# Attention: own-key probability gather moved to ScalarE per head group, mask building moved ahead of use, softmax shift seeded before the reduction

A Trainium2 kernel in raw Bass, reviewed for correctness before it was run.

## The reference

~~~python
import numpy as np
import jax
import jax.numpy as jnp
def _softmax(x, axis=-1):
    return jax.nn.softmax(x, axis=axis)
def _gelu(x):
    return jax.nn.gelu(x, approximate=True)
def _silu(x):
    return jax.nn.silu(x)
def _sigmoid(x):
    return jax.nn.sigmoid(x)
def _layernorm(x, axis=-1, eps=1e-05):
    m = jnp.mean(x, axis=axis, keepdims=True)
    v = jnp.var(x, axis=axis, keepdims=True)
    return (x - m) / jnp.sqrt(v + eps)
def _scatter_add(tgt, idx, src, axis=0):
    return tgt.at[idx].add(src)
def _segment_sum(src, seg, n):
    return jax.ops.segment_sum(src, seg, n)
kernel_name = 'mk_cond_resid_d4_seqx_r8_d177d1'
def setup_inputs(seed: int=0):
    np.random.seed(seed)
    _w = jnp.asarray
    def _rec_inputs():
        import jax
        import jax.numpy as jnp
        _rk = jax.random.key(seed)
        x = -0.000125 + 0.9999 * jax.random.normal(jax.random.fold_in(_rk, 1), (64, 32, 512), jnp.float32)
        _lenS = 32 - jax.random.randint(jax.random.fold_in(_rk, 7), (64,), 0, max(1, 32 // 4) + 1, jnp.int32)
        _lenS2 = 32 - jax.random.randint(jax.random.fold_in(_rk, 8), (64,), 0, max(1, 32 // 4) + 1, jnp.int32)
        itok_B_3_7 = jax.random.randint(jax.random.fold_in(_rk, 11), (64,), 3, 8, jnp.int32)
        itok_B_1_7 = jax.random.randint(jax.random.fold_in(_rk, 12), (64,), 1, 8, jnp.int32)
        itok_B_0_23 = jax.random.randint(jax.random.fold_in(_rk, 13), (64,), 0, 24, jnp.int32)
        itok_Bx16_0_63 = jax.random.randint(jax.random.fold_in(_rk, 14), (64, 16), 0, 64, jnp.int32)
        itok_B_207_1644 = jax.random.randint(jax.random.fold_in(_rk, 15), (64,), 207, 1645, jnp.int32)
        return (x, itok_B_3_7, itok_B_1_7, itok_B_0_23, itok_Bx16_0_63, itok_B_207_1644)
    x, itok_B_3_7, itok_B_1_7, itok_B_0_23, itok_Bx16_0_63, itok_B_207_1644 = _rec_inputs()
    def _L0_cond_setup():
        import jax, jax.numpy as jnp
        import numpy as np
        MAX_LORAS, OUT, IN = (8, 512, 512)
        B, S = (4, 256)
        key = jax.random.key(seed)
        k1, k2, k3 = jax.random.split(key, 3)
        x = jax.random.normal(k1, (B, S, IN), dtype=jnp.float32)
        weight = jax.random.normal(k2, (MAX_LORAS, OUT, IN), dtype=jnp.float32) * 0.02
        adapter_ids = jax.random.randint(k3, (B,), 0, MAX_LORAS, dtype=jnp.int32)
        return {'x': x, 'weight': weight, 'adapter_ids': adapter_ids}
    _L0_cond_all = _L0_cond_setup()
    _L0_cond_in = {k: v for k, v in _L0_cond_all.items() if k in ('weight',)}
    del _L0_cond_all
    def _L1_cond_setup():
        import jax, jax.numpy as jnp
        import numpy as np
        B, S, D_IN, D_OUT = (4, 256, 512, 512)
        N_ADAPTERS, MAX_RANK = (8, 16)
        key = jax.random.key(seed)
        ks = jax.random.split(key, 7)
        x = jax.random.normal(ks[0], (B, S, D_IN), dtype=jnp.float32)
        weight = jax.random.normal(ks[1], (D_OUT, D_IN), dtype=jnp.float32) * (1.0 / np.sqrt(D_IN))
        bias = jax.random.normal(ks[2], (D_OUT,), dtype=jnp.float32) * 0.01
        lora_a_weights = jax.random.normal(ks[3], (N_ADAPTERS, MAX_RANK, D_IN), dtype=jnp.float32) * (1.0 / np.sqrt(D_IN))
        lora_b_weights = jax.random.normal(ks[4], (N_ADAPTERS, D_OUT, MAX_RANK), dtype=jnp.float32) * 0.02
        scaling_factors = jax.random.uniform(ks[5], (N_ADAPTERS,), dtype=jnp.float32, minval=0.5, maxval=2.0)
        adapter_id = jax.random.randint(ks[6], (B,), 0, N_ADAPTERS, dtype=jnp.int64)
        return {'x': x, 'weight': weight, 'bias': bias, 'lora_a_weights': lora_a_weights, 'lora_b_weights': lora_b_weights, 'scaling_factors': scaling_factors, 'adapter_id': adapter_id}
    _L1_cond_all = _L1_cond_setup()
    _L1_cond_in = {k: v for k, v in _L1_cond_all.items() if k in ('weight', 'bias', 'lora_a_weights', 'lora_b_weights', 'scaling_factors')}
    del _L1_cond_all
    def _L2_cond_setup():
        import jax, jax.numpy as jnp
        import numpy as np
        R = 16
        ALPHA = 32
        SCALING = ALPHA / R
        SLOTS = 32
        IN_F = 512
        OUT_F = 512
        B, T = (8, 128)
        key = jax.random.key(seed)
        k1, k2, k3, k4, k5, k6 = jax.random.split(key, 6)
        x = jax.random.normal(k1, (B, T, IN_F), dtype=jnp.float32)
        adapter_mapping = jax.random.randint(k2, (B,), 0, SLOTS, dtype=jnp.int32)
        W = jax.random.normal(k3, (OUT_F, IN_F), dtype=jnp.float32) * 0.02
        b = jax.random.normal(k4, (OUT_F,), dtype=jnp.float32) * 0.02
        lora_As = jax.random.normal(k5, (SLOTS, IN_F, R), dtype=jnp.float32) * 0.02
        lora_Bs = jax.random.normal(k6, (SLOTS, R, OUT_F), dtype=jnp.float32) * 0.02
        return {'x': x, 'adapter_mapping': adapter_mapping, 'W': W, 'b': b, 'lora_As': lora_As, 'lora_Bs': lora_Bs}
    _L2_cond_all = _L2_cond_setup()
    _L2_cond_in = {k: v for k, v in _L2_cond_all.items() if k in ('W', 'b', 'lora_As', 'lora_Bs')}
    del _L2_cond_all
    def _L3_cond_setup():
        import jax, jax.numpy as jnp
        import numpy as np
        B, S, HID = (4, 128, 512)
        D, HQ, HK = (128, 32, 8)
        PAGES, PSIZE, NPP = (64, 32, 16)
        THETA = 10000.0
        EPS = 1e-06
        SCALE = 1.0 / float(np.sqrt(D))
        def _rmsnorm(t, w):
            var = jnp.mean(t * t, axis=-1, keepdims=True)
            return t * jax.lax.rsqrt(var + EPS) * w
        def _rope(t, pos):
            inv_freq = 1.0 / THETA ** (jnp.arange(0, D, 2, dtype=jnp.float32) / D)
            freqs = pos[..., None].astype(jnp.float32) * inv_freq
            cos = jnp.cos(freqs)[:, :, None, :]
            sin = jnp.sin(freqs)[:, :, None, :]
            t1, t2 = (t[..., :D // 2], t[..., D // 2:])
            return jnp.concatenate([t1 * cos - t2 * sin, t2 * cos + t1 * sin], axis=-1)
        key = jax.random.key(seed)
        ks = jax.random.split(key, 10)
        x = jax.random.normal(ks[0], (B, S, HID), jnp.float32)
        Wq = jax.random.normal(ks[1], (HQ * D, HID), jnp.float32) * 0.02
        Wk = jax.random.normal(ks[2], (HK * D, HID), jnp.float32) * 0.02
        Wv = jax.random.normal(ks[3], (HK * D, HID), jnp.float32) * 0.02
        Wo = jax.random.normal(ks[4], (HID, HQ * D), jnp.float32) * 0.02
        q_norm_w = jax.random.uniform(ks[5], (D,), jnp.float32)
        k_norm_w = jax.random.uniform(ks[6], (D,), jnp.float32)
        k_cache = jax.random.normal(ks[7], (PAGES, PSIZE, HK, D), jnp.float32)
        v_cache = jax.random.normal(ks[8], (PAGES, PSIZE, HK, D), jnp.float32)
        block_table = jnp.arange(B * NPP, dtype=jnp.int32).reshape(B, NPP)
        cache_seqlens = jax.random.randint(ks[9], (B,), 0, 475).astype(jnp.int32)
        return dict(x=x, Wq=Wq, Wk=Wk, Wv=Wv, Wo=Wo, q_norm_w=q_norm_w, k_norm_w=k_norm_w, k_cache=k_cache, v_cache=v_cache, block_table=block_table, cache_seqlens=cache_seqlens)
    _L3_cond_all = _L3_cond_setup()
    _L3_cond_in = {k: v for k, v in _L3_cond_all.items() if k in ('Wq', 'Wk', 'Wv', 'Wo', 'q_norm_w', 'k_norm_w', 'k_cache', 'v_cache')}
    del _L3_cond_all
    return {'x': x, 'itok_B_3_7': itok_B_3_7, 'itok_B_1_7': itok_B_1_7, 'itok_B_0_23': itok_B_0_23, 'itok_Bx16_0_63': itok_Bx16_0_63, 'itok_B_207_1644': itok_B_207_1644, 'L0_cond_weight': _L0_cond_in['weight'], 'L1_cond_weight': _L1_cond_in['weight'], 'L1_cond_bias': _L1_cond_in['bias'], 'L1_cond_lora_a_weights': _L1_cond_in['lora_a_weights'], 'L1_cond_lora_b_weights': _L1_cond_in['lora_b_weights'], 'L1_cond_scaling_factors': _L1_cond_in['scaling_factors'], 'L2_cond_W': _L2_cond_in['W'], 'L2_cond_b': _L2_cond_in['b'], 'L2_cond_lora_As': _L2_cond_in['lora_As'], 'L2_cond_lora_Bs': _L2_cond_in['lora_Bs'], 'L3_cond_Wq': _L3_cond_in['Wq'], 'L3_cond_Wk': _L3_cond_in['Wk'], 'L3_cond_Wv': _L3_cond_in['Wv'], 'L3_cond_Wo': _L3_cond_in['Wo'], 'L3_cond_q_norm_w': _L3_cond_in['q_norm_w'], 'L3_cond_k_norm_w': _L3_cond_in['k_norm_w'], 'L3_cond_k_cache': _L3_cond_in['k_cache'], 'L3_cond_v_cache': _L3_cond_in['v_cache']}
def reference(x, itok_B_3_7, itok_B_1_7, itok_B_0_23, itok_Bx16_0_63, itok_B_207_1644, L0_cond_weight, L1_cond_weight, L1_cond_bias, L1_cond_lora_a_weights, L1_cond_lora_b_weights, L1_cond_scaling_factors, L2_cond_W, L2_cond_b, L2_cond_lora_As, L2_cond_lora_Bs, L3_cond_Wq, L3_cond_Wk, L3_cond_Wv, L3_cond_Wo, L3_cond_q_norm_w, L3_cond_k_norm_w, L3_cond_k_cache, L3_cond_v_cache):
    import jax
    import jax.numpy as jnp
    def _L0_cond_ref(x, weight, adapter_ids):
        import jax, jax.numpy as jnp
        import numpy as np
        MAX_LORAS, OUT, IN = (8, 512, 512)
        B, S = (4, 256)
        w = weight[adapter_ids]
        return jnp.einsum('bsi,boi->bso', x, w)
    def _L1_cond_ref(x, weight, bias, lora_a_weights, lora_b_weights, scaling_factors, adapter_id):
        import jax, jax.numpy as jnp
        import numpy as np
        B, S, D_IN, D_OUT = (4, 256, 512, 512)
        N_ADAPTERS, MAX_RANK = (8, 16)
        base = jnp.einsum('bsi,oi->bso', x, weight) + bias
        a_sel = lora_a_weights[adapter_id]
        b_sel = lora_b_weights[adapter_id]
        scale = scaling_factors[adapter_id]
        low = jnp.einsum('bsi,bri->bsr', x, a_sel)
        delta = jnp.einsum('bsr,bor->bso', low, b_sel)
        return base + scale[:, None, None] * delta
    def _L2_cond_ref(x, adapter_mapping, W, b, lora_As, lora_Bs):
        import jax, jax.numpy as jnp
        import numpy as np
        R = 16
        ALPHA = 32
        SCALING = ALPHA / R
        SLOTS = 32
        IN_F = 512
        OUT_F = 512
        B, T = (8, 128)
        base_out = jnp.einsum('bti,oi->bto', x, W) + b
        A = lora_As[adapter_mapping]
        Bm = lora_Bs[adapter_mapping]
        lora_h = jnp.einsum('bti,bir->btr', x, A)
        lora_out = jnp.einsum('btr,bro->bto', lora_h, Bm)
        return base_out + lora_out * SCALING
    def _L3_cond_ref(x, Wq, Wk, Wv, Wo, q_norm_w, k_norm_w, k_cache, v_cache, block_table, cache_seqlens):
        import jax, jax.numpy as jnp
        import numpy as np
        B, S, HID = (4, 128, 512)
        D, HQ, HK = (128, 32, 8)
        PAGES, PSIZE, NPP = (64, 32, 16)
        THETA = 10000.0
        EPS = 1e-06
        SCALE = 1.0 / float(np.sqrt(D))
        def _rmsnorm(t, w):
            var = jnp.mean(t * t, axis=-1, keepdims=True)
            return t * jax.lax.rsqrt(var + EPS) * w
        def _rope(t, pos):
            inv_freq = 1.0 / THETA ** (jnp.arange(0, D, 2, dtype=jnp.float32) / D)
            freqs = pos[..., None].astype(jnp.float32) * inv_freq
            cos = jnp.cos(freqs)[:, :, None, :]
            sin = jnp.sin(freqs)[:, :, None, :]
            t1, t2 = (t[..., :D // 2], t[..., D // 2:])
            return jnp.concatenate([t1 * cos - t2 * sin, t2 * cos + t1 * sin], axis=-1)
        bsz, seqlen, _ = x.shape
        q = jnp.einsum('bsd,ed->bse', x, Wq).reshape(bsz, seqlen, HQ, D)
        k = jnp.einsum('bsd,ed->bse', x, Wk).reshape(bsz, seqlen, HK, D)
        v = jnp.einsum('bsd,ed->bse', x, Wv).reshape(bsz, seqlen, HK, D)
        q = _rmsnorm(q, q_norm_w)
        k = _rmsnorm(k, k_norm_w)
        pos = cache_seqlens[:, None] + jnp.arange(seqlen)[None, :]
        q = _rope(q, pos)
        k = _rope(k, pos)
        L = NPP * PSIZE
        kc = k_cache[block_table].reshape(bsz, L, HK, D)
        vc = v_cache[block_table].reshape(bsz, L, HK, D)
        k_all = jnp.concatenate([kc, k], axis=1)
        v_all = jnp.concatenate([vc, v], axis=1)
        valid_c = jnp.arange(L)[None, :] < cache_seqlens[:, None]
        valid = jnp.concatenate([valid_c, jnp.ones((bsz, seqlen), dtype=bool)], axis=1)
        rep = HQ // HK
        k_all = jnp.repeat(k_all, rep, axis=2)
        v_all = jnp.repeat(v_all, rep, axis=2)
        scores = jnp.einsum('bqhd,bkhd->bhqk', q, k_all) * SCALE
        scores = jnp.where(valid[:, None, None, :], scores, -1e+30)
        probs = jax.nn.softmax(scores, axis=-1)
        o = jnp.einsum('bhqk,bkhd->bqhd', probs, v_all)
        o = o.reshape(bsz, seqlen, HQ * D)
        return jnp.einsum('bse,de->bsd', o, Wo)
    x = x + _L0_cond_ref(x, L0_cond_weight, itok_B_3_7)
    x = x + _L1_cond_ref(x, L1_cond_weight, L1_cond_bias, L1_cond_lora_a_weights, L1_cond_lora_b_weights, L1_cond_scaling_factors, itok_B_1_7)
    x = x + _L2_cond_ref(x, itok_B_0_23, L2_cond_W, L2_cond_b, L2_cond_lora_As, L2_cond_lora_Bs)
    x = x + _L3_cond_ref(x, L3_cond_Wq, L3_cond_Wk, L3_cond_Wv, L3_cond_Wo, L3_cond_q_norm_w, L3_cond_k_norm_w, L3_cond_k_cache, L3_cond_v_cache, itok_Bx16_0_63, itok_B_207_1644)
    return x
_drawn_inputs = setup_inputs
def setup_inputs(seed=0):
    import zlib
    import numpy as np
    out = dict(_drawn_inputs(seed))
    spreads = {}
    factors = {'L1_cond_bias': 8.0,
     'L2_cond_b': 5.437,
     'L3_cond_Wk': 31.878,
     'L3_cond_Wv': 43.034,
     'L3_cond_q_norm_w': 4.447,
     'L3_cond_k_norm_w': 38.097,
     'L3_cond_k_cache': 8.0,
     'L3_cond_v_cache': 8.0}
    for name, (base, spread) in spreads.items():
        noise = np.random.default_rng([zlib.crc32(name.encode()), seed]).standard_normal(out[name].shape)
        drawn = base * np.exp(spread * noise) if base else spread * noise
        out[name] = jnp.asarray(drawn.astype(out[name].dtype))
    for name, factor in factors.items():
        out[name] = (out[name] * factor).astype(out[name].dtype)
    return out
~~~

## The kernel before

This version passed the check below.

Parts that the change does not touch are left out, as marked.

~~~python
import math
from collections import namedtuple
from contextlib import ExitStack
import numpy as np
import concourse.bass as bass
from concourse import mybir
fp32 = mybir.dt.float32
fp32r = mybir.dt.float32r
i32 = mybir.dt.int32
ALU = mybir.AluOpType
ACT = mybir.ActivationFunctionType
AX = mybir.AxisListType
P = 128
NSEQ, SEQ, D = 64, 32, 512
TOK = NSEQ * SEQ
NT = TOK // P
SPT = P // SEQ
KC = D // P
NAD0 = 8
NAD1, NAD2, RANK = 8, 32, 16
DH, HQ, HK = 128, 32, 8
REP = HQ // HK
NPAGE, PSIZE, NPP = 64, 32, 16
NKEY = NPP * PSIZE
NALL = NKEY + SEQ
EPS = 1e-6
SM_SCALE = 1.0 / float(np.sqrt(DH))
MASKED = -1e30
def f32(ap):
    return ap.bitcast(fp32)
class Mem:
    def __init__(self, nc, ctx, tag):
        self.nc, self.ctx, self.tag = nc, ctx, tag
    def sb(self, name, shape, dt=fp32):
        return self.ctx.enter_context(self.nc.sbuf_tensor(f"{self.tag}_{name}", shape, dt))
    def ps(self, name, shape):
        return self.ctx.enter_context(self.nc.psum_tensor(f"{self.tag}_{name}", shape, fp32))
    def sem(self, name):
        return self.ctx.enter_context(self.nc.semaphore(f"{self.tag}_{name}"))
# ... lines 40 to 73 left out
SLOTS = NT0 * SPT
XB = 4
XSEQ = NSEQ + XB * SPT
# ... lines 77 to 90 left out
def layer0(nc, y_stored_pool, x_in, ids, const, w, x_out):
    STAGES = 4
    BY_ACT, BY_POOL = (0, 1), (2, 3)
    with ExitStack() as ctx:
# ... lines 95 to 150 left out
        with nc.Block(no_gpsimd_drain=True) as block:
# ... lines 152 to 191 left out
            def _(act):
                def split_w_hi(a):
                    act.wait_ge(w_loaded[a % STAGES], 16 * (a // STAGES + 1))
                    act.activation(w_hi[:, a, :, :], w_stage[:, a % STAGES, :, :], ACT.Copy).then_inc(w_hi_done, 1)
                def split_hi(t, p):
                    act.wait_ge(xt_done, t + 1)
                    if later(t, 2):
                        act.wait_ge(mm_done, t - 1)
                    act.activation(xt_hi[:, p, :, :], ps_t[:, p, :, :], ACT.Copy).then_inc(hi_done, 1)
                for t in range(2):
                    split_w_hi(t)
# ... lines 203 to 213 left out
            def _(dve):
# ... lines 215 to 223 left out
                def sort():
                    A, Q = NAD0, NSEQ // SPT
# ... lines 226 to 334 left out
def lora_layers(nc, x_in, i, x_out):
    ROWS = (NAD1 * RANK, SPT * RANK)
    with ExitStack() as ctx:
# ... lines 338 to 385 left out
        with nc.Block(no_gpsimd_drain=True) as block:
# ... lines 387 to 442 left out
            def _(act):
                def split_hi(l, t):
                    act.wait_ge(xt_done[l], t + 1)
                    if later(t, 1):
                        act.wait_ge(mm_done[l], t)
                    act.activation(xt_hi[:, l, :, :], ps_t[:, l, :, :], ACT.Copy).then_inc(hi_done[l], 1)
                def low_hi_part(l, t):
                    act.wait_ge(masked[l], t + 1)
                    act.activation(low_hi[l][:, :], low[l][:, :], ACT.Copy).then_inc(low_hi_done[l], 1)
                def adapters_hi(t):
                    act.wait_ge(ab_loaded, 16 * 2 * SPT * (t + 1))
                    if later(t, 1):
                        act.wait_ge(mm_done[1], t)
                    act.activation(a_hi[1][:, :, :].rearrange("p k (s r) -> p s k r", s=SPT), a2_in[:, :, :, :], ACT.Copy)
                    act.activation(b_hi[1][:, :], b2_in[:, :], ACT.Copy).then_inc(ab_hi_done, 1)
                for n, (buf, hi, _, _) in enumerate(weights):
                    act.wait_ge(weights_loaded[n], 16)
                    act.activation(hi, buf, ACT.Copy).then_inc(weights_hi, 1)
                    if n == 0:
                        split_hi(0, 0)
# ... lines 463 to 590 left out
STEPS = 2 * NT
NB = W3 // 2
ALL_STEPS = STEPS * (NB - 1)
FIRST_BYTES = 72256
AFTER_TAIL = 98304
TWO_PI = 2 * np.pi
PI_HI = 6.28125
PI_MID = round((TWO_PI - PI_HI) * 2 ** 21) / 2 ** 21
PI_LO = TWO_PI - PI_HI - PI_MID
ROUND = 1.5 * 2.0 ** 23
PI_MAX = float(np.float32(3.1415925))
def qkv(nc, m, place, both, ahead, x_in, w_all, lens, inv_freq, step_pos, norm_w, q_t, k_t, v_own):
    H = DH // 2
    XB = 4
    LAG = 4
    HI_STEP = {2 + 3 * k: k for k in range(KC)}
    LO_STEP = {3 + 3 * k: k for k in range(KC)}
# ... lines 608 to 712 left out
    def scalar(act):
        def split_hi(g, c, n, k):
# ... lines 715 to 717 left out
            elif later(g, 4):
                act.wait_ge(mm_done, NT * (g - 3))
            act.activation(w_hi[:, c, k, :], w_stage[:, c, k, :], ACT.Copy).then_inc(w_hi_done, 1)
        def x_hi(t):
            act.wait_ge(xt_done, t + 1)
            act.activation(xt_hi[:, :, t * P:(t + 1) * P], ps_t[t % 2], ACT.Copy).then_inc(xhi_done, 1)
        x_hi(0)
        for k in range(KC):
# ... lines 726 to 738 left out
        def normalise(n, j, which):
# ... lines 740 to 743 left out
            for h in range(4):
                last = act.activation(normed[:, p, h, :], ps_y[j % 4][:, h, :], ACT.Copy,
                                      scale=inv_rms[:, p, h:h + 1])
            last.then_inc(normed_ready, 1)
        def evacuate(n, j, which, stores):
# ... lines 749 to 752 left out
            act.activation(out_t[:, p, :, :, :], ps_t[p].rearrange("p h (s q) -> p s h q", s=SPT),
                           ACT.Copy).then_inc(out_ready, 1)
        def copy_v(j):
            act.wait_ge(v_mm_done, j + 1)
            if j >= 2:
                act.wait_ge(v_stored[j % 2], 16 * (j // 2))
            act.activation(v_sb[:, j % 2, :], ps_y[j % 4].rearrange("p h d -> p (h d)"), ACT.Copy)\
               .then_inc(v_ready, 1)
        def pair(b):
# ... lines 762 to 932 left out
                        pe.wait_ge(v_ready, STEPS - 3 + j)
                    else:
                        pe.wait_ge(normed_ready, n - 3)
                    multiply(j, v_mm_done if values else mm_done)
                if not values and is_step(b, j, LAG):
                    turn(*step_before(b, j, LAG))
                if is_last(b):
                    ahead.tensor(pe, j)
        chunk_pairs(pe, pair)
    return Programs(sync, gpsimd, scalar, vector, tensor)
UNITS = 2 * HK
OG = 4
PPP, PIECES, PIECE_Q, PIECE_OWN = 4, 6, 3, 5
EARLY = 6
HI_AT = [(5,), (2,), (3,), (4,), (), (), (0,), (1,)]
LO_AT = [(1,), (5,), (2,), (3,), (4,), (), (), (0,)]
EARLY_PIECES = HI_AT[6] + HI_AT[7]
LATE_PIECES = sum(HI_AT[:EARLY], ())
PIECE_TURN = {c: n + 1 for n, c in enumerate(EARLY_PIECES + LATE_PIECES)}
CACHED = [c for c in range(PIECES) if c not in (PIECE_Q, PIECE_OWN)]
HALF = NALL // 2
NB_P = OG
PAGES_AHEAD = ({2: 0, 4: 1, 6: 2, 8: 4}, {28: 0, 29: 1, 30: 2, 31: 4})
PIECES_AHEAD = {13: 0, 16: 1, 23: 5, 25: 2, 27: 3, 29: 4}
FIRST_HI = [(0, 1), (5,), (2,), (3,), (4,), ()]
FIRST_LO = [(0,), (1,), (5,), (2,), (3,), (4,), ()]
def pages_of(c):
    return (NPP, 1) if c == PIECE_OWN else ((c if c < PIECE_Q else c - 1) * PPP, PPP)
def attention(nc, m, place, both, pool_sems, k_pages, v_pages, table, lens, key_at, q_t, k_own, v_own, o_t, inv_t):
    first, rest = place
    ident, step_sb = both.ident, both.step
    ps_s, ps_pt, ps_o = both.ps_s, both.ps_pt, both.ps_o
    table_sb, key_sb = first.sb("table", [P, NSEQ * NPP], i32), first.sb("key_at", [P, NKEY])
    lens_sb, lens_f = first.sb("lens", [P, NSEQ], i32), first.sb("lens_f", [P, NSEQ])
    row_sb = first.sb("row", [P, NSEQ * NPP // PPP], i32)
    rows_now = first.sb("rows_now", [P, 2, NPP // PPP], i32)
    def keys_and_queries(at, p):
        return (at.sb(f"k_raw{p}", [P, NPP + 1, HK * PSIZE]), at.sb(f"q_raw{p}", [P, HK * P]),
                at.sb(f"k_hi{p}", [P, HK, NALL], fp32r), at.sb(f"q_hi{p}", [P, HK, P], fp32r),
                at.sb(f"q_lo{p}", [P, HK, P], fp32r), at.sb(f"k_lo{p}", [P, HK, NALL], fp32r))
    k_raw, q_raw, k_hi, q_hi, q_lo, k_lo = zip(keys_and_queries(first, 0), keys_and_queries(rest, 1))
    v0, vo0 = rest.sb("v0", [P, NPP // PPP, HK * DH]), rest.sb("vo0", [P, HK // OG, OG, DH])
    mask, prob = rest.sb("mask", [P, 2, NALL]), rest.sb("prob", [P, NB_P, NALL])
    shift, total, inv_q = rest.sb("shift", [P, NB_P]), rest.sb("total", [P, 2, HK]), rest.sb("inv_q", [P, 2, HK])
    rest.reach(AFTER_TAIL)
    o_sb, pt_sb = rest.sb("o", [P, 2, HK, P]), rest.sb("pt", [P, OG, NKEY // P, P])
    p_own, pto_sb, inv_sb = rest.sb("p_own", [P, 2, OG, SEQ]), rest.sb("pto", [P, 2, P]), rest.sb("inv", [HK, 2, P])
    vo_sb = [vo0, rest.sb("vo1", [P, HK // OG, OG, DH])]
    v_sb = [v0, rest.sb("v1", [P, NPP // PPP, HK * DH])]
    zeroed = m.sem("zeroed")
    small_loaded, lens_and_masks = m.sem("small_loaded"), m.sem("lens_and_masks")
    q_loaded, own_k_loaded, own_v_loaded, o_stored, inv_stored = pool_sems
    k_loaded = [m.sems(f"k_loaded{p}_", PIECE_Q) + [q_loaded[p]] + m.sems(f"k_loaded{p}__", 1) + [own_k_loaded[p]]
                for p in range(2)]
    v_loaded, rows_ready, rows_copied = m.sems("v_loaded", 2), m.sem("rows_ready"), m.sem("rows_copied")
    hi_done, lo_done = m.sem("hi_done"), m.sem("lo_done")
    s_done = m.sem("s_done")
    masked = m.sem("masked")
    exp_done, gathered, inverted = m.sem("exp_done"), m.sem("gathered"), m.sem("inverted")
    t_done, own_t_done = m.sem("t_done"), m.sem("own_t_done")
    pt_ready, pto_ready = m.sem("pt_ready"), m.sem("pto_ready")
    pv_done = m.sem("pv_done")
    o_ready, inv_ready = m.sem("o_ready"), m.sem("inv_ready")
    def piece(c, p):
        if c == PIECE_Q:
            return q_raw[p][:, :], *(b[p][:, :, :].rearrange("p h q -> p (h q)") for b in (q_hi, q_lo))
        at, n = pages_of(c)
        return (k_raw[p][:, at:at + n, :].rearrange("p n (h k) -> p n h k", h=HK),
                *(b[p][:, :, at * PSIZE:(at + n) * PSIZE].rearrange("p h (n k) -> p n h k", n=n) for b in (k_hi, k_lo)))
    def group_before(i, j, n):
        g = j // OG - n
        return (i, g) if g >= 0 else (i - 1, g + UNITS // OG)
    def spare(half, rows):
        return ps_s[0:rows, 0, half, D - P:D]
    def load_pages(sp, s, p, c):
        first_page, n = pages_of(c)
        pages = nc.values_load_multi_w_load_instructions(
            table_sb[0:1, bass.ds(s * NPP + first_page, n)], engines=[mybir.EngineType.SP], min_val=0,
            max_val=NPAGE - 1, skip_runtime_bounds_check_because="block tables name pages")[1]
        for at, page in enumerate(pages):
            sp.dma_start(k_raw[p][:, first_page + at, :], k_pages[bass.ds(page, 1)]).then_inc(k_loaded[p][c], 16)
    def sync_ahead(sp, j):
        if j == 0:
            sp.dma_start(table_sb[:, :], table).then_inc(small_loaded, 16)
            sp.dma_start(lens_sb[:, :], lens).then_inc(small_loaded, 16)
            sp.dma_start(key_sb[:, :], key_at).then_inc(small_loaded, 16)
        if j == 2:
            sp.wait_ge(small_loaded, 48)
        if j in PAGES_AHEAD[0]:
            load_pages(sp, 0, 0, PAGES_AHEAD[0][j])
        if j in PAGES_AHEAD[1]:
            sp.wait_ge(both.mm_done, ALL_STEPS)
            load_pages(sp, 1, 1, PAGES_AHEAD[1][j])
    def hi_part(act, s, turn, p, c):
        raw, hi, _ = piece(c, p)
        act.wait_ge(k_loaded[p][c], 16 * (1 if c == PIECE_Q else pages_of(c)[1]) * turn)
        if later(s, 2):
            act.wait_ge(s_done, HK * (s - 1))
        act.activation(hi, raw, ACT.Copy).then_inc(hi_done, 1)
    def lo_part(dve, s, p, c):
        raw, hi, lo = piece(c, p)
        dve.wait_ge(hi_done, PIECES * s + PIECE_TURN[c])
        dve.tensor_tensor(lo, raw, f32(hi), ALU.subtract).then_inc(lo_done, 1)
    def exponential(act, u, j):
        b = j % NB_P
        act.wait_ge(masked, u + 1)
        act.activation(prob[:, b, :], prob[:, b, :], ACT.Exp, bias=shift[:, b:b + 1], scale=-1.0,
                       accum_out=total[:, j // HK, j % HK:j % HK + 1]).then_inc(exp_done, 1)
    def scalar_ahead(act, j):
        if j in PIECES_AHEAD:
            hi_part(act, 0, 1, 0, PIECES_AHEAD[j])
        if j == STEPS + 1:
            exponential(act, 0, 0)
    row_f = k_raw[0][:, NPP, :]
    def make_mask(dve, s, p):
        dve.tensor_scalar(mask[:, p, 0:NKEY], key_sb[:, :], lens_f[:, bass.ds(s, 1)], MASKED,
                          ALU.is_ge, ALU.mult).then_inc(lens_and_masks, 1)
        dve.wait_ge(lens_and_masks, s + 2)
    def mask_and_max(dve, u, j):
        b = j % NB_P
        dve.tensor_tensor_reduce(
            out=prob[:, b, :].rearrange("p (a n) -> p a n", a=2), in0=ps_s[:, j % 2, :, 0:HALF],
            in1=mask[:, j // HK, :].rearrange("p (a n) -> p a n", a=2), scale=-SM_SCALE, scalar=3e38, op0=ALU.add, op1=ALU.min,
            accum_out=shift[:, b:b + 1]).then_inc(masked, 1)
    def vector_ahead(dve, j):
        if j == 4:
            dve.wait_ge(small_loaded, 48)
            dve.tensor_copy(lens_f[:, :], lens_sb[:, :]).then_inc(lens_and_masks, 1)
        if 4 <= j < 4 + PPP:
            at = slice((j - 4) * PSIZE, (j - 3) * PSIZE)
            dve.tensor_copy(row_f[at, :], table_sb[at, :].rearrange("p (n m) -> p n m", m=PPP)[:, :, j - 4])\
               .then_inc(rows_ready, 1)
        if j == 4 + PPP:
            dve.wait_ge(rows_ready, PPP)
            dve.tensor_scalar(row_f, row_f, float(PSIZE), step_sb[:, 0:1], ALU.mult, ALU.add).then_inc(rows_ready, 1)
        if j == 5 + PPP:
            dve.wait_ge(rows_ready, PPP + 1)
            dve.tensor_copy(row_sb[:, :], row_f).then_inc(rows_ready, 1)
        if j - 1 in PIECES_AHEAD:
            lo_part(dve, 0, 0, PIECES_AHEAD[j - 1])
        if j == STEPS:
            dve.wait_ge(lens_and_masks, 1)
            dve.wait_ge(zeroed, 1)
            make_mask(dve, 0, 0)
            dve.wait_ge(s_done, 1)
            mask_and_max(dve, 0, 0)
    def scores(pe, i, u, j):
        p, h = j // HK, j % HK
        if h == 0:
            pe.wait_ge(lo_done, PIECES * (2 * i + p + 1))
        if later(u, 2):
            pe.wait_ge(masked, u - 1)
        if j % OG == 2 and later(u, OG + 2):
            pe.wait_ge(pto_ready, UNITS // OG * i + j // OG)
        if h == 2 and later(u, HK + 2):
            pe.wait_ge(inv_ready, 2 * i + p)
        for half in range(2):
            keys = slice(half * HALF, (half + 1) * HALF)
            mm = three_pass(pe, ps_s[:, j % 2, half, 0:HALF], q_hi[p][:, h, :], q_lo[p][:, h, :],
                            k_hi[p][:, h, keys], k_lo[p][:, h, keys], True, True)
        mm.then_inc(s_done, 1)
    def tensor_ahead(pe, j):
        if j == STEPS - 1:
            scores(pe, 0, 0, 0)
        if j == STEPS:
            pe.wait_ge(both.normed_ready, ALL_STEPS - 2)
            scores(pe, 0, 1, 1)
    def sync(sp):
        def load_k(s, p):
            for c in PIECE_TURN:
                if c in CACHED:
                    if later(s, 2):
                        sp.wait_ge(lo_done, PIECES * (s - 2) + PIECE_TURN[c])
                    load_pages(sp, s, p, c)
        def pair(i, last):
            if not last:
                for p in range(2):
                    load_k(2 * i + 2 + p, p)
        in_pairs(sp, NSEQ // 2, pair)
    def gpsimd(pool):
        def load_q(s, p):
            if later(s, 2):
                pool.wait_ge(lo_done, PIECES * (s - 2) + PIECE_TURN[PIECE_Q])
            pool.dma_start(q_raw[p][:, :], q_t[bass.ds(s, 1)].rearrange("s d g x -> s d (g x)"))\
                .then_inc(k_loaded[p][PIECE_Q], 16)
        def load_own_k(s, p):
            if later(s, 2):
                pool.wait_ge(lo_done, PIECES * (s - 2) + PIECE_TURN[PIECE_OWN])
            pool.dma_start(k_raw[p][:, NPP, :], k_own[bass.ds(s, 1)]).then_inc(k_loaded[p][PIECE_OWN], 16)
        def load_own_v(s, p):
            if later(s, 2):
                pool.wait_ge(pv_done, HK * (s - 1))
            rows = v_own[bass.ds(s * SEQ, SEQ), :].rearrange("k (g u d) -> k g u d", g=HK // OG, u=OG)
            for u in range(OG):
                if u == 1:
                    pool.tensor_copy(rows_now[:, p, :], row_sb[:, bass.ds(s * (NPP // PPP), NPP // PPP)])\
                        .then_inc(rows_copied, 1)
                    pool.wait_ge(rows_copied, s + 1)
                pool.dma_start(vo_sb[p][u * SEQ:(u + 1) * SEQ, :, u, :], rows[:, :, u, :])\
                    .then_inc(own_v_loaded[p], 16)
        def load_v(s, p):
            for c in range(NPP // PPP):
                pool.indirect_dma_start(
                    v_sb[p][:, c, :], None, v_pages.rearrange("n k x -> (n k) x"),
                    bass.IndirectOffsetOnAxis(ap=rows_now[:, p, c:c + 1], axis=0)).then_inc(v_loaded[p], 16)
        def store(s, p):
            pool.wait_ge(o_ready, (HK // OG) * (s + 1))
            pool.dma_start(o_t[bass.ds(s, 1)], o_sb[:, p, :, :].rearrange("p h q -> p (h q)"))\
                .then_inc(o_stored[p], 16)
            pool.wait_ge(inv_ready, s + 1)
            pool.dma_start(inv_t[bass.ds(s, 1)].rearrange("s (h q) -> (s h) q", h=HK), inv_sb[:, p, :])\
                .then_inc(inv_stored[p], 16)
        for p in range(2):
            pool.wait_ge(both.stored[p], 16 * (STEPS // 2) * (NB - 2))
        load_q(0, 0)
        pool.wait_ge(both.stored[0], 16 * ((STEPS // 2) * (NB - 2) + NT // 2 + 1))
        pool.wait_ge(rows_ready, PPP + 2)
        load_own_k(0, 0)
        for p in range(2):
            pool.wait_ge(both.v_stored[p], 16 * STEPS // 2)
        pool.wait_ge(both.mm_done, ALL_STEPS)
        pool.memset(mask[:, :, NKEY:NALL], 0.0).then_inc(zeroed, 1)
        load_q(1, 1)
        load_own_k(1, 1)
        pool.memset(vo_sb[0][:, :, :, :], 0.0).then_inc(zeroed, 1)
        pool.wait_ge(zeroed, 2)
        load_own_v(0, 0)
        load_v(0, 0)
        for p in range(2):
            pool.wait_ge(both.stored[p], 16 * ALL_STEPS // 2)
        pool.memset(vo_sb[1][:, :, :, :], 0.0).then_inc(zeroed, 1)
        pool.wait_ge(zeroed, 3)
        def pair(i, last):
            for p in range(2):
                s = 2 * i + p
                if not last:
                    load_q(s + 2, p)
                    load_own_k(s + 2, p)
                if not (last and p):
                    load_own_v(s + 1, 1 - p)
                    load_v(s + 1, 1 - p)
                if later(s, 1):
                    store(s - 1, 1 - p)
        in_pairs(pool, NSEQ // 2, pair)
        store(NSEQ - 1, 1)
        for p in range(2):
            pool.wait_ge(o_stored[p], 16 * NSEQ // 2)
            pool.wait_ge(inv_stored[p], 16 * NSEQ // 2)
    def scalar(act):
        def copy_pt(u, j):
            act.wait_ge(t_done, u + 1)
            if later(u, OG):
                act.wait_ge(pv_done, u - OG + 1)
            act.activation(pt_sb[:, j % OG, :, :], ps_pt[:, j % 2, :, :], ACT.Copy).then_inc(pt_ready, 1)
        exponential(act, 1, 1)
        def pair(i, last):
            for j in range(UNITS):
                u = UNITS * i + j
                if not (last and j >= UNITS - 2):
                    exponential(act, u + 2, (j + 2) % UNITS)
                if not later(u, EARLY):
                    for c in FIRST_HI[j]:
                        hi_part(act, 1, 1, 1, c)
                elif not (last and j >= EARLY):
                    ahead = j // HK + (2 if j % HK >= EARLY else 1)
                    for c in HI_AT[j % HK]:
                        hi_part(act, 2 * i + ahead, i + ahead // 2 + 1, ahead % 2, c)
                copy_pt(u, j)
        in_pairs(act, NSEQ // 2, pair)
    def vector(dve):
        def wait_for_scores(s, u, j):
            if j % HK == 0:
                make_mask(dve, s, j // HK)
            dve.wait_ge(s_done, u + 1)
            if later(u, NB_P):
                dve.wait_ge(t_done, u - NB_P + 1)
        def gather(u, j):
            dve.wait_ge(exp_done, u + 1)
            dve.tensor_copy(p_own[:, j // OG % 2, j % OG, :], prob[:, j % NB_P, NKEY:NALL]).then_inc(gathered, 1)
        def copy_own(i, g):
            dve.wait_ge(own_t_done, UNITS // OG * i + g + 1)
            if later(i, 1) or g >= 2:
                dve.wait_ge(pv_done, UNITS * i + OG * (g - 1))
            dve.tensor_copy(pto_sb[:, g % 2, :], spare(1, P)).then_inc(pto_ready, 1)
        def invert(i, p):
            dve.wait_ge(exp_done, UNITS * i + HK * (p + 1))
            dve.reciprocal(inv_q[:, p, :], total[:, p, :]).then_inc(inverted, 1)
        def copy_inv(i, p):
            dve.wait_ge(own_t_done, UNITS // OG * i + HK // OG * (p + 1))
            if later(i, 1):
                dve.wait_ge(inv_stored[p], 16 * i)
            dve.tensor_copy(inv_sb[:, p, :], spare(0, HK)).then_inc(inv_ready, 1)
        def copy_o(i, g):
            p = g // 2
            dve.wait_ge(pv_done, UNITS * i + OG * (g + 1))
            if later(i, 1):
                dve.wait_ge(o_stored[p], 16 * i)
            dve.tensor_copy(o_sb[:, p, (g % 2) * OG:(g % 2 + 1) * OG, :], ps_o[:, g % 2, :, :])\
               .then_inc(o_ready, 1)
        dve.wait_ge(s_done, 2)
        gather(0, 0)
        mask_and_max(dve, 1, 1)
        def pair(i, last):
            for j in range(UNITS):
                u, s, p = UNITS * i + j, 2 * i + j // HK, j // HK
                if not (last and j >= UNITS - 2):
                    wait_for_scores(2 * i + (j + 2) // HK, u + 2, (j + 2) % UNITS)
                if not (last and j >= UNITS - 1):
                    gather(u + 1, (j + 1) % UNITS)
                if not (last and j >= UNITS - 2):
                    mask_and_max(dve, u + 2, (j + 2) % UNITS)
                if j % HK == HK - 2:
                    invert(i, p)
                if j % OG == 3:
                    copy_own(i, j // OG)
                if j % HK == HK - 1:
                    copy_inv(i, p)
                if not later(u, HK - 1):
                    for c in FIRST_LO[j]:
                        lo_part(dve, 1, 1, c)
                elif not (last and j >= HK - 1):
                    ahead = 2 if j % HK == HK - 1 else 1
                    for c in LO_AT[j % HK]:
                        lo_part(dve, s + ahead, (p + ahead) % 2, c)
                if j % OG == 1 and later(u, 2 * OG):
                    copy_o(*group_before(i, j, 2))
            if last:
                copy_o(i, UNITS // OG - 2)
                copy_o(i, UNITS // OG - 1)
        in_pairs(dve, NSEQ // 2, pair)
    def tensor(pe):
        def transpose(u, j):
            pe.wait_ge(exp_done, u + 1)
            if later(u, 2):
                pe.wait_ge(pt_ready, u - 1)
            for c in range(NKEY // P):
                mm = pe.transpose(ps_pt[:, j % 2, c, :], prob[:, j % NB_P, c * P:(c + 1) * P], ident[:, :])
            mm.then_inc(t_done, 1)
        def transpose_own(i, u, j, last):
            p, g = j // HK, j // OG
            if not (last and j == UNITS - 1):
                pe.wait_ge(masked, u + 2)
            pe.wait_ge(gathered, u + 1)
            mm = pe.transpose(spare(1, P), p_own[:, g % 2, :, :].rearrange("p u k -> p (u k)"), ident[:, :])
            if j % HK == HK - 1:
                pe.wait_ge(inverted, 2 * i + p + 1)
                mm = pe.transpose(spare(0, HK), inv_q[:, p, :], ident[:, :])
            mm.then_inc(own_t_done, 1)
        def outputs(i, u, j):
            p, h, g = j // HK, j % HK, j // OG
            if h == 0:
                pe.wait_ge(v_loaded[p], 16 * (NPP // PPP) * (i + 1))
                pe.wait_ge(own_v_loaded[p], 16 * OG * (i + 1))
            if j % OG == 0 and later(u, 2 * OG):
                pe.wait_ge(o_ready, (UNITS // OG) * i + g - 1)
            pe.wait_ge(pt_ready, u + 1)
            if not later(u, 1):
                pe.wait_ge(both.out_ready, ALL_STEPS)
            out = ps_o[:, g % 2, j % OG, :]
            for c in range(NKEY // P):
                pe.matmul(out, v_sb[p][:, c, h * DH:(h + 1) * DH], pt_sb[:, j % OG, c, :],
                          start=(c == 0), stop=False)
            pe.wait_ge(pto_ready, UNITS // OG * i + g + 1)
            pe.matmul(out, vo_sb[p][:, g % 2, j % OG, :], pto_sb[:, g % 2, :],
                      start=False, stop=True).then_inc(pv_done, 1)
        pe.wait_ge(both.normed_ready, ALL_STEPS)
        def pair(i, last):
            for j in range(UNITS):
                u = UNITS * i + j
                if not (last and j >= UNITS - 2):
                    scores(pe, i + (j + 2) // UNITS, u + 2, (j + 2) % UNITS)
                if j % OG == OG - 1:
                    transpose_own(i, u, j, last)
                if j >= OG:
                    outputs(i, u - OG, j - OG)
                elif later(u, OG):
                    outputs(i - 1, u - OG, UNITS - OG + j)
                transpose(u, j)
            if last:
                for j in range(UNITS - OG, UNITS):
                    outputs(i, UNITS * i + j, j)
        in_pairs(pe, NSEQ // 2, pair)
    return Ahead(sync_ahead, scalar_ahead, vector_ahead, tensor_ahead), Programs(sync, gpsimd, scalar, vector, tensor)
def qkv_and_attention(nc, pool_sems, x_in, w_all, lens_tok, inv_freq, step_pos, norm_w, k_pages, v_pages, table, lens, key_at,
                      q_t, k_own, v_own, o_t, inv_t):
    base = -(-nc.sbuf_base // 32) * 32
    with ExitStack() as ctx:
        m = Mem(nc, ctx, "both")
        shared = Region(nc, "both", base + FIRST_BYTES)
        ident, step = shared.sb("ident", [P, P]), shared.sb("step", [P, 1])
        ps_s, ps_pt, ps_o = m.ps("ps_s", [P, 2, 2, D]), m.ps("ps_pt", [P, 2, NKEY // P, P]), m.ps("ps_o", [P, 2, OG, P])
        ps_y = [ps_s[:, 1, n, :].rearrange("p (h d) -> p h d", h=4) for n in range(2)] + [ps_pt[:, n, :, :] for n in range(2)]
        ps_t = [ps_o[:, n, :, :] for n in range(2)]
        both = Both(ident, m.sem("ident_ready"), step, ps_s, ps_pt, ps_o, ps_y, ps_t, m.sem("mm_done"), m.sem("normed_ready"),
                    m.sem("rotated_ready"), m.sem("out_ready"), m.sems("stored", 2), m.sems("v_stored", 2))
        place = lambda tag: (Region(nc, tag, base), Region(nc, tag, shared.at))
        ahead, att = attention(nc, Mem(nc, ctx, "att"), place("att"), both, pool_sems, k_pages, v_pages, table, lens, key_at,
                               q_t, k_own.rearrange("s d c x -> s d (c x)"), v_own, o_t, inv_t)
        proj = qkv(nc, Mem(nc, ctx, "qkv"), place("qkv"), both, ahead, x_in, w_all, lens_tok, inv_freq, step_pos, norm_w,
                   q_t, k_own, v_own)
        with nc.Block(no_gpsimd_drain=True) as block:
            @block.sync
            def _(sp):
                proj.sync(sp)
                att.sync(sp)
            @block.gpsimd
            def _(pool):
                proj.gpsimd(pool)
                att.gpsimd(pool)
            @block.scalar
            def _(act):
                proj.scalar(act)
                att.scalar(act)
            @block.vector
            def _(dve):
                proj.vector(dve)
                att.vector(dve)
            @block.tensor
            def _(pe):
                proj.tensor(pe)
                att.tensor(pe)
def output_projection(nc, x_in, o_t, inv_t, w, x_out):
    HH = HQ // 2
    WG = 4
    GROUPS, STAGES = HQ // WG, 2
    with ExitStack() as ctx:
        m = Mem(nc, ctx, "out")
        w_stage = m.sb("w_stage", [P, STAGES, WG, D])
        w_hi, w_lo = m.sb("w_hi", [P, HQ, D], fp32r), m.sb("w_lo", [P, HQ, D], fp32r)
        o_sb = m.sb("o", [P, 2, SPT, HH, SEQ])
        inv_sb = m.sb("inv", [P, SPT, HH * SEQ])
        oh_sb, ol_sb = m.sb("o_hi", [P, 2, HH, P], fp32r), m.sb("o_lo", [P, 2, HH, P], fp32r)
        x_sb, y_sb = m.sb("x", [P, D]), m.sb("y", [P, D])
        ps_y = m.ps("ps_y", [P, 2, D])
        w_loaded = m.sems("w_loaded", STAGES)
        w_hi_done, w_split = m.sem("w_hi_done"), m.sem("w_split")
        o_loaded, x_loaded = m.sems("o_loaded", 2), m.sem("x_loaded")
        inv_loaded, scaled = m.sem("inv_loaded"), m.sem("scaled")
        hi_done, split_done = m.sem("hi_done"), m.sem("split_done")
        half_done = m.sem("half_done")
        y_ready, y_stored = m.sem("y_ready"), m.sem("y_stored")
        with nc.Block(no_gpsimd_drain=True) as block:
            @block.sync
            def _(sp):
                def load_o(t, half):
                    sp.dma_start(o_sb[:, half, :, :, :].rearrange("p s h q -> p s (h q)"),
                                 o_t[bass.ds(t * SPT, SPT), :, half * HH * SEQ:(half + 1) * HH * SEQ]
                                 .rearrange("s d n -> d s n")).then_inc(o_loaded[half], 16)
                def load_inv(t, half):
                    sp.dma_start(inv_sb[:, :, :],
                                 inv_t[bass.ds(t * SPT, SPT), half * HH * SEQ:(half + 1) * HH * SEQ]
                                 .unsqueeze(0).to_broadcast([P, SPT, HH * SEQ])).then_inc(inv_loaded, 16)
                def load_w(g):
                    if g >= STAGES:
                        sp.wait_ge(w_split, g - STAGES + 1)
                    sp.dma_start(w_stage[:, g % STAGES, :, :], w[g]).then_inc(w_loaded[g % STAGES], 16)
                for half in range(2):
                    load_o(0, half)
                    if half:
                        sp.wait_ge(scaled, 1)
# ... lines 1393 to 1412 left out
            def _(act):
                def split_w_hi(g):
                    act.wait_ge(w_loaded[g % STAGES], 16 * (g // STAGES + 1))
                    act.activation(w_hi[:, g * WG:(g + 1) * WG, :], w_stage[:, g % STAGES, :, :], ACT.Copy)\
                       .then_inc(w_hi_done, 1)
                def split_hi(n, t, p):
# ... lines 1419 to 1421 left out
                    act.activation(oh_sb[:, p, :, :].rearrange("p h (s q) -> p s h q", s=SPT),
                                   o_sb[:, p, :, :, :], ACT.Copy).then_inc(hi_done, 1)
                for g in range(GROUPS):
                    if g % (GROUPS // 2) == 0:
# ... lines 1426 to 1488 left out
def conditioned_stack(nc, i, out):
    def scratch(name, shape):
        return nc.dram_tensor(name, shape, fp32, kind="Internal").ap()
# ... lines 1492 to 1504 left out
def laid_out(a):
# ... lines 1506 to 1511 left out
    return {
# ... lines 1513 to 1537 left out
        "lens_all": everywhere(lens),
        "key_at": everywhere(np.arange(NKEY).astype(np.float32)),
        "wo": a["L3_cond_Wo"].T.reshape(8, HQ // 8, DH, D).transpose(0, 2, 1, 3),
    }
def kernel(**inputs):
# ... lines 1543 to 1547 left out
    aps = {name[3:]: nc.dram_tensor(name, v.shape, mybir.dt.from_np(v.dtype), kind="ExternalInput").ap()
           for name, v in arrays.items()}
    out = nc.dram_tensor("out", (TOK, D), fp32, kind="ExternalOutput").ap()
# ... lines 1551 to 1554 left out
~~~

## The change

The change takes work and stalls off VectorE in the attention loop. ScalarE now copies the own-key columns of four units into `p_own` with one activation per group, in place of one VectorE copy per unit. The next sequence's mask is built several units before it is needed, so its completion wait no longer falls directly after the instruction. Each `shift` column is set to 3e38 before the min-reduction that fills it.

~~~diff
--- before.py
+++ after.py
@@ -1046,11 +1046,11 @@
     row_f = k_raw[0][:, NPP, :]
     def make_mask(dve, s, p):
         dve.tensor_scalar(mask[:, p, 0:NKEY], key_sb[:, :], lens_f[:, bass.ds(s, 1)], MASKED,
                           ALU.is_ge, ALU.mult).then_inc(lens_and_masks, 1)
-        dve.wait_ge(lens_and_masks, s + 2)
     def mask_and_max(dve, u, j):
         b = j % NB_P
+        dve.memset(shift[:, b:b + 1], 3e38)
         dve.tensor_tensor_reduce(
             out=prob[:, b, :].rearrange("p (a n) -> p a n", a=2), in0=ps_s[:, j % 2, :, 0:HALF],
             in1=mask[:, j // HK, :].rearrange("p (a n) -> p a n", a=2), scale=-SM_SCALE, scalar=3e38, op0=ALU.add, op1=ALU.min,
             accum_out=shift[:, b:b + 1]).then_inc(masked, 1)
@@ -1073,8 +1073,9 @@
         if j == STEPS:
             dve.wait_ge(lens_and_masks, 1)
             dve.wait_ge(zeroed, 1)
             make_mask(dve, 0, 0)
+            dve.wait_ge(lens_and_masks, 2)
             dve.wait_ge(s_done, 1)
             mask_and_max(dve, 0, 0)
     def scores(pe, i, u, j):
         p, h = j // HK, j % HK
@@ -1183,8 +1184,13 @@
             act.wait_ge(t_done, u + 1)
             if later(u, OG):
                 act.wait_ge(pv_done, u - OG + 1)
             act.activation(pt_sb[:, j % OG, :, :], ps_pt[:, j % 2, :, :], ACT.Copy).then_inc(pt_ready, 1)
+        def gather(i, u, g):
+            act.wait_ge(exp_done, u + 1)
+            if later(u, 2 * OG):
+                act.wait_ge(own_t_done, UNITS // OG * i + g - 1)
+            act.activation(p_own[:, g % 2, :, :], prob[:, :, NKEY:NALL], ACT.Copy).then_inc(gathered, 1)
         exponential(act, 1, 1)
         def pair(i, last):
             for j in range(UNITS):
                 u = UNITS * i + j
@@ -1196,20 +1202,21 @@
                 elif not (last and j >= EARLY):
                     ahead = j // HK + (2 if j % HK >= EARLY else 1)
                     for c in HI_AT[j % HK]:
                         hi_part(act, 2 * i + ahead, i + ahead // 2 + 1, ahead % 2, c)
+                if j % OG == 1:
+                    gather(i, u + 2, j // OG)
                 copy_pt(u, j)
         in_pairs(act, NSEQ // 2, pair)
     def vector(dve):
-        def wait_for_scores(s, u, j):
+        def wait_for_scores(i, s, u, j):
             if j % HK == 0:
-                make_mask(dve, s, j // HK)
+                dve.wait_ge(lens_and_masks, s + 2)
+            if later(u, NB_P):
+                if j % OG == 0:
+                    dve.wait_ge(gathered, UNITS // OG * i + j // OG)
+                dve.wait_ge(t_done, u - NB_P + 1)
             dve.wait_ge(s_done, u + 1)
-            if later(u, NB_P):
-                dve.wait_ge(t_done, u - NB_P + 1)
-        def gather(u, j):
-            dve.wait_ge(exp_done, u + 1)
-            dve.tensor_copy(p_own[:, j // OG % 2, j % OG, :], prob[:, j % NB_P, NKEY:NALL]).then_inc(gathered, 1)
         def copy_own(i, g):
             dve.wait_ge(own_t_done, UNITS // OG * i + g + 1)
             if later(i, 1) or g >= 2:
                 dve.wait_ge(pv_done, UNITS * i + OG * (g - 1))
@@ -1229,18 +1236,14 @@
                 dve.wait_ge(o_stored[p], 16 * i)
             dve.tensor_copy(o_sb[:, p, (g % 2) * OG:(g % 2 + 1) * OG, :], ps_o[:, g % 2, :, :])\
                .then_inc(o_ready, 1)
         dve.wait_ge(s_done, 2)
-        gather(0, 0)
         mask_and_max(dve, 1, 1)
         def pair(i, last):
             for j in range(UNITS):
                 u, s, p = UNITS * i + j, 2 * i + j // HK, j // HK
                 if not (last and j >= UNITS - 2):
-                    wait_for_scores(2 * i + (j + 2) // HK, u + 2, (j + 2) % UNITS)
-                if not (last and j >= UNITS - 1):
-                    gather(u + 1, (j + 1) % UNITS)
-                if not (last and j >= UNITS - 2):
+                    wait_for_scores(i + (j + 2) // UNITS, 2 * i + (j + 2) // HK, u + 2, (j + 2) % UNITS)
                     mask_and_max(dve, u + 2, (j + 2) % UNITS)
                 if j % HK == HK - 2:
                     invert(i, p)
                 if j % OG == 3:
@@ -1255,8 +1258,10 @@
                     for c in LO_AT[j % HK]:
                         lo_part(dve, s + ahead, (p + ahead) % 2, c)
                 if j % OG == 1 and later(u, 2 * OG):
                     copy_o(*group_before(i, j, 2))
+                if j % HK == 2 and not (last and p):
+                    make_mask(dve, s + 1, 1 - p)
             if last:
                 copy_o(i, UNITS // OG - 2)
                 copy_o(i, UNITS // OG - 1)
         in_pairs(dve, NSEQ // 2, pair)
@@ -1271,9 +1276,9 @@
         def transpose_own(i, u, j, last):
             p, g = j // HK, j // OG
             if not (last and j == UNITS - 1):
                 pe.wait_ge(masked, u + 2)
-            pe.wait_ge(gathered, u + 1)
+            pe.wait_ge(gathered, UNITS // OG * i + g + 1)
             mm = pe.transpose(spare(1, P), p_own[:, g % 2, :, :].rearrange("p u k -> p (u k)"), ident[:, :])
             if j % HK == HK - 1:
                 pe.wait_ge(inverted, 2 * i + p + 1)
                 mm = pe.transpose(spare(0, HK), inv_q[:, p, :], ident[:, :])
~~~

## The check

The check is the build for the chip, then a run in the instruction-level simulator with its race detector on. The run must end, and the outputs must be finite and agree with the reference within bounds. The ways it can end:

A. it passes
B. a data race: two accesses to the same memory (SBUF, PSUM or DRAM) that nothing orders, a PSUM bank conflict among them
C. a semaphore race: a wait that different increments can meet, or an increment or clear that is not ordered with a wait and can change what the wait sees
D. deadlock or hang: instructions wait on each other for ever, whether the build finds the cycle, the simulator stops, or the run times out
E. NaN or inf turns up in an output or on the way
F. wrong values: finite, but they differ from the reference by more than the check allows
G. a read of memory that was never written or still holds another tile's data, or an access out of bounds
H. the build refuses the kernel: no space, an operand or instruction that the hardware rules do not allow, or a check of the builder such as low-precision accumulation
I. the chip stops the program with an error

## The review, before the run

The review follows the moved buffers and semaphores, taking unit u = 16i + j and group k = u // 4.

**`prob`, new reader on ScalarE.** The gather reads all four buffers with `prob[:, :, NKEY:NALL]`. It runs at `j % OG == 1`, after `exponential(act, u + 2, ...)`. At j = 1, exponentials 0 to 3 have been issued and `act.wait_ge(exp_done, u + 1)` with u = 3 waits for 4, which covers ScalarE reading its own writes. In the last pair, exponential 15 is issued at j = 13, the same trip as the last gather.

VectorE overwrites `prob[0]` at unit 4k+4. It first waits `gathered` for `UNITS // OG * i + j // OG`: 1 at unit 4, and 4 at unit 16, where the passed i is already `i + (j + 2) // UNITS`. Units 4k+5 to 4k+7 follow in VectorE's program order. The `t_done` wait against the PE transposes is kept.

**`p_own`.** It is double-buffered by g % 2. Global group k waits `own_t_done >= k - 1`, so group k-2 has been transposed. PE waits `gathered >= 4i + g + 1`, one increment per group. The old per-unit count is replaced in every place that used it.

The memory lies past `AFTER_TAIL` and may have belonged to the projection. The old writer was VectorE after `s_done` 2 and `exp_done` 1. The new writer runs after `masked` 4, which carries VectorE's history, so it knows at least as much.

**`mask`.** `make_mask(dve, s + 1, 1 - p)` runs at `j % HK == 2`. The other mask half was last read at unit 8s-1. By then VectorE has waited `t_done >= 8s + 1`, which implies `exp_done` and `masked` for that unit. The read is guarded by `dve.wait_ge(lens_and_masks, s + 2)` at the first unit of each sequence, where lens counts 1 and masks 0..s count s+1. The prologue has its own wait for 2. `not (last and p)` stops at sequence 63.

**Lost `exp_done` waits on VectorE.** Rewriting `prob[b]` or `shift[b]` still follows `t_done`, which PE raises only after `exp_done`. For units 1 to 3 no earlier unit used the buffer. The projection's use of that area is closed by `zeroed` 1, which follows `mm_done` and `v_stored`; unit 0 already relied on that. `invert` has its own wait.

**Deadlock.** VectorE trip 4k+2 needs the ScalarE gather of trip 4k+1. That gather needs `masked` 4k+4, from VectorE trip 4k+1. ScalarE must also finish `copy_pt(4k)`, which needs PE trip 4k. PE trip 4k needs `pto_ready` k from VectorE trip 4k-1. Every edge points to earlier work. The `hi_part` before the gather depends on loads released by much older `lo_done` counts. PE's `masked >= u + 2` at trip 4k+3 needs VectorE trip 4k+2, also acyclic.

**PSUM.** The spare columns and their `masked` and `pto_ready` guards are unchanged, and the new gather touches SBUF only.

**Shapes and numerics.** Source and destination are both [128, 4, 32] fp32, and a Copy changes no value. 3e38 fits fp32 and equals the reduction's `scalar`, so the min is unaffected.

**Least trusted place.** `dve.memset(shift[:, b:b + 1], 3e38)` is followed at once by the reduction whose `accum_out` is the same column, with no semaphore between. The Trainium skill (VectorE: DVE Perf Modes) warns that a same-engine read after write needs a semaphore. Here the second access is a write on an in-order engine. The earlier version passed without any seed, so the reduction does not appear to depend on the old contents. With running minima left over from other units, the widely spread scores would very likely have underflowed some rows. ScalarE reads the column only after `masked`, raised by the later instruction. If the detector demands a semaphore even for write after write on one engine, this line is where it would stop.

Chances: A 64, B 26, C 2, D 3, E 1, F 2, G 1, H 1, I 0.

Forecast: A

## The result

The version failed with a data race.

~~~text
RaceCondition: Single-core race (core 0)
WRITE(att_shift_3584) without proper synchronization with prior op WRITE(att_shift_3584) which is DVE instruction #1302, but this WRITE is only synchronized with DVE instructions through #1301.
Prior Instruction I-9263 : DVE Memset wait:S[att_s_done]>=1 out=[dt.float32@att_shift_3584_set:[[4, 128], [1, 1]]] mode=Const constant=2137108966 
Current Instruction I-9264 : DVE TENSOR_TENSOR_REDUCE_ADD_MIN out=[dt.float32@att_prob_3583_set:[[2176, 128], [1, 544]], dt.float32@att_shift_3584_set:[[4, 128], [1, 1]]] in=[dt.float32@both_ps_s_set:[[2048, 128], [512, 2], [1, 272]], dt.float32@att_mask_3582_set:[[1088, 128], [1, 544]], 300000000000000000000000000000000000000, -0.08838834764831843] isa_opcode=174 verify=True op_name=TENSOR_TENSOR_REDUCE_ADD_MIN rd1_en=True subdim=0 shape=CustomDveShape.TTSS imm2=0.0 row=1 perf_max=0 stateful=False 
~~~

## The repair

A later version passed the same check. Against the failing version:

~~~diff
--- before.py
+++ after.py
@@ -967,18 +967,19 @@
     row_sb = first.sb("row", [P, NSEQ * NPP // PPP], i32)
     rows_now = first.sb("rows_now", [P, 2, NPP // PPP], i32)
     def keys_and_queries(at, p):
         return (at.sb(f"k_raw{p}", [P, NPP + 1, HK * PSIZE]), at.sb(f"q_raw{p}", [P, HK * P]),
                 at.sb(f"k_hi{p}", [P, HK, NALL], fp32r), at.sb(f"q_hi{p}", [P, HK, P], fp32r),
                 at.sb(f"q_lo{p}", [P, HK, P], fp32r), at.sb(f"k_lo{p}", [P, HK, NALL], fp32r))
     k_raw, q_raw, k_hi, q_hi, q_lo, k_lo = zip(keys_and_queries(first, 0), keys_and_queries(rest, 1))
     v0, vo0 = rest.sb("v0", [P, NPP // PPP, HK * DH]), rest.sb("vo0", [P, HK // OG, OG, DH])
     mask, prob = rest.sb("mask", [P, 2, NALL]), rest.sb("prob", [P, NB_P, NALL])
+    ahead_of_max = rest.sb("ahead_of_max", [P, NB_P])
     shift, total, inv_q = rest.sb("shift", [P, NB_P]), rest.sb("total", [P, 2, HK]), rest.sb("inv_q", [P, 2, HK])
     rest.reach(AFTER_TAIL)
     o_sb, pt_sb = rest.sb("o", [P, 2, HK, P]), rest.sb("pt", [P, OG, NKEY // P, P])
     p_own, pto_sb, inv_sb = rest.sb("p_own", [P, 2, OG, SEQ]), rest.sb("pto", [P, 2, P]), rest.sb("inv", [HK, 2, P])
     vo_sb = [vo0, rest.sb("vo1", [P, HK // OG, OG, DH])]
     v_sb = [v0, rest.sb("v1", [P, NPP // PPP, HK * DH])]
     zeroed = m.sem("zeroed")
     small_loaded, lens_and_masks = m.sem("small_loaded"), m.sem("lens_and_masks")
     q_loaded, own_k_loaded, own_v_loaded, o_stored, inv_stored = pool_sems
@@ -1043,19 +1044,19 @@
             hi_part(act, 0, 1, 0, PIECES_AHEAD[j])
         if j == STEPS + 1:
             exponential(act, 0, 0)
     row_f = k_raw[0][:, NPP, :]
     def make_mask(dve, s, p):
         dve.tensor_scalar(mask[:, p, 0:NKEY], key_sb[:, :], lens_f[:, bass.ds(s, 1)], MASKED,
                           ALU.is_ge, ALU.mult).then_inc(lens_and_masks, 1)
     def mask_and_max(dve, u, j):
         b = j % NB_P
-        dve.memset(shift[:, b:b + 1], 3e38)
+        dve.memset(ahead_of_max[:, b:b + 1], 0.0)
         dve.tensor_tensor_reduce(
             out=prob[:, b, :].rearrange("p (a n) -> p a n", a=2), in0=ps_s[:, j % 2, :, 0:HALF],
             in1=mask[:, j // HK, :].rearrange("p (a n) -> p a n", a=2), scale=-SM_SCALE, scalar=3e38, op0=ALU.add, op1=ALU.min,
             accum_out=shift[:, b:b + 1]).then_inc(masked, 1)
     def vector_ahead(dve, j):
         if j == 4:
             dve.wait_ge(small_loaded, 48)
             dve.tensor_copy(lens_f[:, :], lens_sb[:, :]).then_inc(lens_and_masks, 1)
         if 4 <= j < 4 + PPP:
~~~

## Which parts matter

Each of these was run through the same check:

- only the part of the repair at lines 976 to 976 (from `shift, total, inv_q = rest.sb("shift", [P, NB_P]), rest.sb("total", [P`) of the failing version: failed with a data race, as before

## Why

The fault is the line the change put at the head of `mask_and_max`: `dve.memset(shift[:, b:b + 1], 3e38)`. The next VectorE instruction is the reduction with `accum_out=shift[:, b:b + 1]`. Both write the same column of `shift`. The memset has no `then_inc`, and no wait stands between the two.

The message names this pair. The prior write is a DVE Memset of constant 2137108966, which is 0x7F61B1E6, the fp32 bit pattern of 3e38. The current write is the reduction. Its `prob` output has 544 elements per partition, which is NALL = 512 + 32. Its second output is the `[1, 1]` column of `shift`.

The memset carries `wait:S[att_s_done]>=1`. That wait places it at unit 0. `vector_ahead` has `dve.wait_ge(s_done, 1)` just before `mask_and_max(dve, 0, 0)`, while unit 1 waits for 2 and `wait_for_scores` starts at 3.

At that point the order on VectorE is as follows:

- `make_mask(dve, 0, 0)` raises `lens_and_masks`, and the wait for 2 makes that instruction known to be complete.
- The wait for `s_done` follows.
- The memset, DVE instruction #1302, writes `shift` column 0.
- The reduction writes column 0 with no evidence that #1302 has completed.

The checker says the reduction is synchronized only through #1301, one short of the memset. Issue order on VectorE does not count as synchronization for this pair. Every later call of `mask_and_max` repeats the pair, but the run stopped at the first.

The version before the change had no such pair. Two reductions that write the same `shift` column are four units apart. From unit 4 on, `dve.wait_ge(t_done, u - NB_P + 1)` stands between them. That count follows `exp_done`, which follows `masked`, which the earlier reduction raised.

The repair changes two lines. One redirects the memset to `ahead_of_max[:, b:b + 1]` with value 0.0. The other allocates `ahead_of_max`. The allocation alone was run and still failed with a data race, so the redirect is what clears the race, and it needs the allocation only as a place to write.

This is a cure and not a silencing, because `shift` again has a single writer per unit. The value does not suffer. The tool's input list for the reduction holds `ps_s`, `mask`, 3e38 and the scale, and not `shift`, so the reduction starts from its own immediate. The seed was dead.

No line shown reads `ahead_of_max`. A smaller repair to try is deleting the memset outright (not run). The earlier kernel passed without it, but its mask wait and gather were placed differently. Whether the remaining memset does anything useful as an instruction between others is not settled.

The ScalarE `gather`, the new `gathered` counts, the early `make_mask` and the changed waits have nothing to do with the failure. The repaired version keeps all of them and passes.

## On a chip

Nothing shown settles harm on a chip. The Trainium skill's page "VectorE: DVE Perf Modes" measures stale same-engine reads after writes with no semaphore between, and gives no measurement for two writes. If the memset did land last, `exponential` would take 3e38 as its bias, and the exponential of that is far beyond what fp32 holds; but the reduction has 544 elements to go through before its result is complete, so that order looks unlikely.

## The review in hindsight

The review found the right line, named it as the place of least trust and described what would fail there, yet forecast A with B at 26.

The step that went wrong is "Here the second access is a write on an in-order engine." It assumed that program order on VectorE is enough for two writes to one address, and took two writes as exempt because the page's warning names reads after writes. The same page says the gap between two operations is not a data-visibility fence, which gives no reason to exempt writes.

The code offered a hint. When `row_f` is rewritten in place, VectorE first waits for its own copies with `dve.wait_ge(rows_ready, PPP)`, though that instruction also reads `row_f`. In the earlier kernel, reuse of a `shift` column was behind `t_done`. The memset was the one VectorE write in `attention` with no `then_inc`, so no wait could name its completion before the reduction.

The remark that the min is unaffected by the seed was sound, but it answers a question about values and not about order. The remaining traces, of `gathered`, `p_own`, the mask and the deadlock edges, agree with the repaired version passing with those parts in place.

## What to carry to other kernels

When a change adds an initialising write just before an instruction that writes the same bytes on the same VectorE queue, look for the `then_inc` on the first and the wait before the second. In this run the race detector did not accept issue order on VectorE as ordering for two writes. Check also whether the consumer reads the seeded location at all: a reduction that takes its start value as an immediate needs no seed.
